# Masked cross-attention followed by a top-one routed mixture of experts

A Trainium2 kernel in raw Bass, and a series of changes to it. Each change is traced through the code, then its result is given.

The kernel runs eight batches through a software pipeline: iteration `i` from -2 to 9 prepares batch `A = i + 2`, works on masks and maxima for `M = i + 1`, scores batch `i`, finishes attention for `C = i - 1` and routes `R = i - 2`, each in eight steps `f`. The tensor queue does transposes and matmuls into eight PSUM banks, the scalar queue copies high parts and takes exponentials, the vector queue forms low parts, statistics and routing, and the pool queue handles powers and index movement. Operands are split into a high and a low part, and `three` sums three of the products. Tokens of the first six batches are sorted into 19 blocks and multiplied by one expert each through `TURN` and `PROD`; the last two batches go through all eight experts as sixteen dense units. Counting semaphores order everything across queues, and `link` makes the vector queue wait for its own instruction.

## The inputs

The reference program's inputs, by name, type and shape:

~~~text
x: float32 [8, 256, 256]
ctx_1024: float32 [8, 120, 256]
mask_SxS2_bk1: bool [256, 120]
mask_BxS2_bf0: bool [8, 120]
L0_xattn_Wq: float32 [256, 256]
L0_xattn_bq: float32 [256]
L0_xattn_Wk: float32 [256, 256]
L0_xattn_bk: float32 [256]
L0_xattn_Wv: float32 [256, 256]
L0_xattn_bv: float32 [256]
L0_xattn_Wo: float32 [256, 256]
L0_xattn_bo: float32 [256]
L0_ffn_router_w: float32 [256, 8]
L0_ffn_router_b: float32 [8]
L0_ffn_expert_w: float32 [8, 256, 256]
L0_ffn_expert_b: float32 [8, 256]
~~~

## The kernel

This version passes the check below. Parts that the changes do not touch are left out, as marked.

~~~python
from contextlib import ExitStack
import concourse.bass as bass
from concourse import mybir
F32 = mybir.dt.float32
F32R = mybir.dt.float32r
BF16 = mybir.dt.bfloat16
U8 = mybir.dt.uint8
U32 = mybir.dt.uint32
ALU = mybir.AluOpType
ACT = mybir.ActivationFunctionType
AX_X = mybir.AxisListType.X
P = 128
BIG = float(2 ** 100)
EPS = 1e-5
def xattn_moe_kernel(nc, x, ctx_in, attn_mask, key_mask, Wq, bq, Wk, bk, Wv, bv, Wo, bo,
                     router_w, router_b, expert_w, expert_b, out):
    B, T, D = x.shape
    S = ctx_in.shape[1]
    E = router_w.shape[1]
    H = 16
    DK = D // H
    SCALE = 1.0 / float(DK) ** 0.5
    KC = D // P
    TH = T // P
    HC = H // KC
    G = 4
    NF = H // 2
    NM = TH * H // G
    NT = B * TH
    SB = B - 2
    NS = SB * TH
    NB = NS + E - 1
    EP = E // 2
    NU = TH * EP
    HR = 4
    es = ExitStack()
    scr_h = nc.dram_tensor("sorted_h", [NB * P, D], F32).ap()
    scr_y = nc.dram_tensor("sorted_y", [NB * P, D], F32).ap()
    with es:
        def sb(name, shape, dt=F32):
            return es.enter_context(nc.sbuf_tensor(name, shape, dt))
        def sem(name):
            return es.enter_context(nc.semaphore(name))
# ... lines 44 to 66 left out
        XR = B
# ... lines 68 to 92 left out
        PR = 4
# ... lines 94 to 146 left out
        ps = [es.enter_context(nc.psum_tensor(f"ps{i}", [P, 512], F32)) for i in range(8)]
        TR, PJ, OV = ps[0], ps[1], ps[7]
        MX = [ps[2], ps[3]]
        ST = [ps[4], ps[5]]
        RT = ps[6]
        RTk = RT[:, :].rearrange("p (k t) -> p k t", k=KC)
        TRk = TR[:, :].rearrange("p (k t) -> p k t", k=KC)
        PJk = PJ[:, :].rearrange("p (k t) -> p k t", k=KC)
        OVg = OV[:, :].rearrange("p (g t) -> p g t", g=2)
        WB = [MX[0], MX[1], ST[0], ST[1]]
        S_ = {}
        def s(name):
            if name not in S_:
                S_[name] = sem(name)
            return S_[name]
        for n in ("d_w d_e d_bias d_z d_c0 d_c1 d_k0 d_k1 d_out d_sc "
                  "c_pool c_dve p_w p_dn v_dn a_T a_dT a_w v_w a_e v_e "
                  "g_r1 g_r2 p_xT p_q p_cT p_k p_v p_st p_pv p_mx p_T p_ot p_on p_op p_hT p_lg p_lt p_dT p_bs p_y "
                  "a_xH a_qH a_cH a_kH a_kb a_exp a_onH a_hH a_lg a_le "
                  "v_ve1 v_xn v_xL v_qL v_cL v_kL v_kbL v_va v_tb v_mx v_ov v_on v_rd v_onL v_x1 v_ve2 v_hn v_hL v_lc v_lg v_dsp v_acc v_y "
                  "a_ov g_xbo v_cum v_rk a_r v_r p_rk v_be v_idx p_bT a_bH v_bL p_by a_y v_fin "
                  "dve").split() + [f"d_x{b}" for b in range(B)] + [f"d_hb{i}" for i in range(HR)] + [f"d_gy{i}" for i in range(NS)] + [f"d_ys{i}" for i in range(HR)]:
            s(n)
        block = es.enter_context(nc.Block())
        ITER = range(-2, B + 2)
        MAXIMA = [[0, 1], [2], [3], [4], [5], [6], [7], []]
        def hidden_buf(b):
            return (xH, xL) if b == B - 1 else (hH, hL)
        def unit(u):
            b, n = SB + u // NU, u % NU
            return b, n // TH, n % TH, (ST[0], ST[1], MX[0], MX[1])[u % 4]
        TURN = [MX[0][:, 0:D], ST[0][:, 0:D]]
        PROD = [MX[1][:, 0:D], ST[1][:, 0:D]]
        @block.sync
        def _(sp):
            def load(b):
                sp.dma_start(xr[:, b, :, :], x[b].rearrange("(h p) d -> p h d", p=P)).then_inc(s(f"d_x{b}"), 16)
                if b >= 2:
                    sp.wait_ge(s("p_cT"), b - 1)
                sp.dma_start(ctxs[:, b % 2, :], ctx_in[b]).then_inc(s(f"d_c{b % 2}"), 16)
                if b >= 2:
                    sp.wait_ge(s("v_tb"), b - 1)
                sp.dma_start(kp8[:, b % 2, :], key_mask[b].partition_broadcast(P)).then_inc(s(f"d_k{b % 2}"), 16)
            load(0)
            for i, w in enumerate((Wq, Wk, Wv, Wo)):
                sp.dma_start(w_nat[:, i, :, :], w.rearrange("(k p) d -> p k d", p=P)).then_inc(s("d_w"), 16)
            sp.dma_start(bq_c[:, :], bq.rearrange("(m p) -> p m", p=P), allow_slow_non_contiguous=True).then_inc(s("d_bias"), 16)
            sp.dma_start(bk_c[:, :], bk.rearrange("(m p) -> p m", p=P), allow_slow_non_contiguous=True).then_inc(s("d_bias"), 16)
            sp.dma_start(am8[:, :, :], attn_mask.rearrange("(h p) s -> p h s", p=P)).then_inc(s("d_bias"), 16)
            sp.dma_start(bo_b[:, :], bo.partition_broadcast(P)).then_inc(s("d_bias"), 16)
            sp.dma_start(bv_b[:, :], bv.partition_broadcast(P)).then_inc(s("d_bias"), 16)
            sp.dma_start(rb_b[:, :], router_b.partition_broadcast(P)).then_inc(s("d_bias"), 16)
            sp.dma_start(eb[:, :], expert_b).then_inc(s("d_bias"), 16)
            sp.dma_start(r_nat[:, :, :], router_w.rearrange("(k p) e -> p k e", p=P)).then_inc(s("d_bias"), 16)
            load(1)
            sp.dma_start(e_nat[:, :, :], expert_w.rearrange("e (k p) d -> k p e d", p=P)[0]).then_inc(s("d_e"), 16)
            sp.wait_ge(s("c_dve"), 3)
            sp.dma_start(scr_h.rearrange("(p n) d -> p n d", p=P),
                         zer[:, :].unsqueeze(1).to_broadcast([P, NB, D])).then_inc(s("d_z"), 16)
            load(2)
            load(3)
            sp.wait_ge(s("v_e"), 1)
            sp.dma_start(e_nat[:, :, :], expert_w.rearrange("e (k p) d -> k p e d", p=P)[1]).then_inc(s("d_e"), 16)
            for b in range(4, B):
                load(b)
            def load_block(j):
                if j >= HR:
                    sp.wait_ge(s("p_bT"), j - HR + 1)
                sp.dma_start(hb[:, j % HR, :], scr_h[j * P:(j + 1) * P, :]).then_inc(s(f"d_hb{j % HR}"), 16)
            def store_block(j):
                sp.wait_ge(s("a_y"), j + 1)
                sp.dma_start(scr_y[j * P:(j + 1) * P, :], yb[:, j % HR, :]).then_inc(s(f"d_ys{j % HR}"), 16)
            sp.wait_ge(s("v_e"), KC)
            sp.wait_ge(s("d_sc"), 16 * NS)
            for j in range(HR):
                load_block(j)
            for j in range(NB):
                if j + HR < NB:
                    load_block(j + HR)
                store_block(j)
            for t in list(range(NS, NT)) + list(range(NS)):
                if t < NS:
                    sp.wait_ge(s("v_fin"), t + 1)
                else:
                    sp.wait_ge(s("v_dn"), (t // TH - SB) * NU + (EP - 1) * TH + t % TH + 1)
                sp.dma_start(out[t // TH, (t % TH) * P:(t % TH + 1) * P, :], xr[:, t // TH, t % TH, :]).then_inc(s("d_out"), 16)
            sp.wait_ge(s("d_out"), 16 * NT)
        @block.gpsimd
        def _(pool):
# ... lines 236 to 267 left out
            def rsqrt1(b):
                pool.wait_ge(s("v_ve1"), b + 1)
                if b >= 1:
                    pool.wait_ge(s("v_xn"), b)
                pool.tensor_tensor(rs1[:, :], ve1[:, :], mhalf[:, :], ALU.pow).then_inc(s("g_r1"), 1)
            def add_bo(b):
                pool.wait_ge(s("v_xn"), b + 1)
                pool.tensor_tensor(xr[:, b, :, :], xr[:, b, :, :], bo_b[:, :].unsqueeze(1).to_broadcast([P, TH, D]),
                                   ALU.add).then_inc(s("g_xbo"), 1)
            def rsqrt2(b):
                pool.wait_ge(s("v_ve2"), b + 1)
                if b >= 1:
                    pool.wait_ge(s("v_hn"), b)
                pool.tensor_tensor(rs2[:, :], ve2[:, :], mhalf[:, :], ALU.pow).then_inc(s("g_r2"), 1)
# ... lines 282 to 296 left out
            for i in ITER:
# ... lines 298 to 300 left out
                if 0 <= i - 1 < B:
                    rsqrt2(i - 1)
                if i - 2 == SB - 1:
                    scatter()
            gather()
        def dense(i, f):
            if i == B:
                n = [0, 1, 2, 3, 4, 5, 6, 7, NU]
                return range(n[f], n[f + 1])
            return range(0)
        def dense_sum(i, f):
            if i == B:
                n = [0, 0, 0, 0, 0, 2, 4, 6, NU][f:f + 2]
                return range(n[0], n[1])
            return range(0)
        def steps(i, f):
            if i == B + 1:
                return range(2 * f, 2 * f + 2)
            return range(0)
        STEPS_LEFT = range(2 * NF, NB + 1)
        DENSE_LEFT = range(NU, 2 * NU)
        RTb = RT[:, 0:KC * T // 2].bitcast(BF16).rearrange("p (c t) -> p c t", c=KC)
        @block.tensor
        def _(pe):
# ... lines 325 to 332 left out
            def three(out_ap, l, r):
                n = 0
                for k in range(KC):
                    for a, c in ((l[0], r[0]), (l[0], r[1]), (l[1], r[0])):
                        n += 1
                        t = pe.matmul(out_ap, a(k), c(k), start=(n == 1), stop=(n == 3 * KC))
                return t
            def turn4(src):
                for k in range(KC):
                    for h in range(TH):
                        t = pe.transpose(TRk[:, k, h * P:(h + 1) * P], src(h, k), identf[:, :])
                return t
            def a_ctx_turn(b):
                pe.wait_ge(s(f"d_c{b % 2}"), 16 * (b // 2 + 1))
                for k in range(KC):
                    t = pe.transpose(TR[:, k * S:(k + 1) * S], ctxs[:, b % 2, k * P:(k + 1) * P], identf[0:S, 0:S])
                t.then_inc(s("p_cT"), 1)
            def a_keys(b):
                pe.wait_ge(s("v_cL"), b + 1)
                for m in range(KC):
                    t = three(PJ[:, m * S:(m + 1) * S],
                              (lambda k: wH[:, 1, k, m * P:(m + 1) * P], lambda k: wL[:, 1, k, m * P:(m + 1) * P]),
                              (lambda k: cH[:, k, :], lambda k: cL[:, k, :]))
                t.then_inc(s("p_k"), 1)
            def a_values(b):
                t = three(TR[0:S, 0:D], (lambda k: cH[:, k, :], lambda k: cL[:, k, :]),
                          (lambda k: wH[:, 2, k, :], lambda k: wL[:, 2, k, :]))
                t.then_inc(s("p_v"), 1)
            def a_x_turn(b):
                pe.wait_ge(s("v_xn"), b + 1)
                turn4(lambda h, k: xn[:, h, k * P:(k + 1) * P]).then_inc(s("p_xT"), 1)
# ... lines 364 to 370 left out
            def mx(b, i):
# ... lines 372 to 377 left out
                if n >= 2:
                    pe.wait_ge(s("v_mx"), n - 1)
                o = MX[i % 2][:, 0:G * S]
                hd = c * HC + q * G
                pe.matmul(o, qH[:, b % 3, c, h * P:(h + 1) * P], kbH[:, b % 3, hd:hd + G, :], start=True, stop=False)
# ... lines 383 to 390 left out
            def st(b, f):
# ... lines 392 to 398 left out
                for j in range(2):
                    hd = 2 * f + j
                    c = hd // HC
                    o = ST[f % 2][0:S, j * T:(j + 1) * T]
                    pe.matmul(o, kbH[:, b % 3, hd, :], qH[:, b % 3, c, :], start=True, stop=False)
                    pe.matmul(o, kbL[:, b % 2, hd, :], qH[:, b % 3, c, :], start=False, stop=False)
# ... lines 405 to 407 left out
            def pv(b, g):
                pe.wait_ge(s("a_exp"), NF * b + 2 * g + 2)
                pe.wait_ge(s("v_va"), b + 1)
                if g % 2 == 0 and (b or g):
                    pe.wait_ge(s("a_ov"), 2 * b + g // 2)
                for j in range(G):
# ... lines 414 to 417 left out
            def c_out_turn(b):
                pe.wait_ge(s("a_ov"), 2 * b + 2)
                for h, bank in enumerate((TR, PJ)):
                    if h == 0:
                        read("v_va", b + 3)
                        read("v_hL", b - 1)
                    else:
                        read("v_kL", b + 3)
                    for g in range(H // G):
                        t = pe.transpose(bank[:, g * P:(g + 1) * P], ou[:, g, h * P:(h + 1) * P], identf[:, :])
                    t.then_inc(s("p_ot"), 1)
            def c_norm_turn(b):
                pe.wait_ge(s("v_on"), TH * (b + 1))
                turn4(lambda h, k: on[:, h, k * P:(k + 1) * P]).then_inc(s("p_on"), 1)
            def c_project(b):
                pe.wait_ge(s("v_onL"), b + 1)
                for h in range(TH):
                    t = three(PJk[:, h, :],
                              (lambda k: oH[:, k, h * P:(h + 1) * P], lambda k: oL[:, k, h * P:(h + 1) * P]),
                              (lambda k: wH[:, 3, k, :], lambda k: wL[:, 3, k, :]))
                t.then_inc(s("p_op"), 1)
            def c_hidden_turn(b):
                pe.wait_ge(s("v_hn"), b + 1)
                turn4(lambda h, k: hn[:, TH * b + h, k * P:(k + 1) * P]).then_inc(s("p_hT"), 1)
# ... lines 442 to 452 left out
            def r_gates_turn(b):
                pe.wait_ge(s("v_dsp"), b + 1)
                for h in range(TH):
                    t = pe.transpose(RT[0:E, h * P:(h + 1) * P], dsp[:, b % 2, h, :], identf[:, :])
                t.then_inc(s("p_dT"), 1)
            def r_bias(b):
                for h in range(TH):
                    t = pe.matmul(RTk[:, h, :], dT[:, h * P:(h + 1) * P], eb[:, :], start=True, stop=True)
                t.then_inc(s("p_bs"), 1)
            def r_ranks():
                n = NS * E
                pe.matmul(RT[:, 0:n], utri[:, :], oh[:, 0:NS, :], start=True, stop=False)
                pe.matmul(RT[:, 0:n], onesb[:, :], cum[:, 0:NS, :], start=False, stop=True)
                pe.matmul(RT[:, n:n + E], onesb[:, :], cum[:, NS, :], start=True, stop=True).then_inc(s("p_rk"), 1)
            experts = {}
            def block_step(j):
                if j < NB:
                    if j == 0:
                        pe.wait_ge(s("v_be"), 1)
                        pe.wait_ge(s("v_dn"), NU)
                    experts[j] = pe.value_load(be[0:1, j:j + 1], min_val=0, max_val=E - 1)
                    pe.wait_ge(s(f"d_hb{j % HR}"), 16 * (j // HR + 1))
                    if j >= 2:
                        pe.wait_ge(s("v_bL"), j - 1)
                    for k in range(KC):
                        t = pe.transpose(TURN[j % 2][:, k * P:(k + 1) * P], hb[:, j % HR, k * P:(k + 1) * P], identf[:, :])
                    t.then_inc(s("p_bT"), 1)
                if j >= 1:
                    m = j - 1
                    e = experts.pop(m)
                    pe.wait_ge(s("v_bL"), m + 1)
                    if m >= 2:
                        pe.wait_ge(s("a_y"), m - 1)
                    three(PROD[m % 2].rearrange("p (o d) -> p o d", o=1),
                          (lambda k: bH[:, m % 2, k, :], lambda k: bL[:, m % 2, k, :]),
                          (lambda k: eH[:, k, bass.ds(e, 1), :], lambda k: eL[:, k, bass.ds(e, 1), :])).then_inc(s("p_by"), 1)
            def dense_unit(u):
                b, p, h, bank = unit(u)
                if u == 0:
                    pe.wait_ge(s("v_e"), KC)
                if u % NU == 0:
                    pe.wait_ge(s("v_hL"), b + 1)
                if u == 0:
                    pe.wait_ge(s("a_exp"), NF * B)
                if u >= 4:
                    pe.wait_ge(s("v_dn"), u - 3)
                if u == NU:
                    pe.wait_ge(s("a_y"), NB)
                hi, lo = hidden_buf(b)
                three(bank[:, :].rearrange("p (e d) -> p e d", e=2),
                      (lambda k: hi[:, k, h * P:(h + 1) * P], lambda k: lo[:, k, h * P:(h + 1) * P]),
                      (lambda k: eH[:, k, 2 * p:2 * p + 2, :], lambda k: eL[:, k, 2 * p:2 * p + 2, :])).then_inc(s("p_dn"), 1)
            def read(name, b, per=1):
                if 0 <= b < B:
                    pe.wait_ge(s(name), per * (b + 1))
            a_ctx_turn(0)
            for i in ITER:
                A, M, C, R = i + 2, i + 1, i - 1, i - 2
                isA, isM, isS, isC, isR = (0 <= n < B for n in (A, M, i, C, R))
                for f in range(NF):
                    if isS and f:
                        st(i, f)
                    if isM:
                        for n in MAXIMA[f]:
                            mx(M, n)
                    if f == 0:
                        if isC:
                            pv(C, 3)
                        if isA:
                            read("v_x1", R)
                            read("v_qL", M)
# ... lines 524 to 528 left out
                    if f == 1:
                        if isA:
                            read("v_hL", R)
                            a_values(A)
# ... lines 533 to 538 left out
                    if f == 2:
                        if isC:
                            c_out_turn(C)
                        if isR:
                            r_turn(R)
                    if f == 3:
                        if isS:
                            pv(i, 0)
                        if isA:
                            read("v_va", A)
                            if isC:
                                pe.wait_ge(s("v_on"), TH * C + 1)
                            a_x_turn(A)
                    if f == 4:
                        if isC:
                            read("v_xL", A)
                            c_norm_turn(C)
                        if isA:
                            read("v_kL", A)
                            a_queries(A)
                    if f == 5:
                        if isS:
                            pv(i, 1)
                        if isC:
                            read("v_qL", A)
                            c_project(C)
                        if isR:
                            r_gates_turn(R)
                    if f == 6:
                        if i + 3 < B:
                            read("v_onL", C)
                            read("v_xL", A)
                            a_ctx_turn(i + 3)
                        if isR:
                            pe.wait_ge(s("a_dT"), R + 1)
                            if R == SB - 1:
                                r_ranks()
                                pe.wait_ge(s("v_rk"), 1)
                            r_bias(R)
                    if f == 7:
                        if isC:
                            read("v_cL", i + 3)
                            c_hidden_turn(C)
                        if isM:
                            read("v_acc", R)
                            turn_bias(M)
                        if isS:
                            pv(i, 2)
                    for u in dense(i, f):
                        dense_unit(u)
                    for j in steps(i, f):
                        block_step(j)
            for j in STEPS_LEFT:
                block_step(j)
            for u in DENSE_LEFT:
                dense_unit(u)
        @block.scalar
        def _(act):
            for i in range(4):
                act.wait_ge(s("p_w"), i + 1)
                act.activation(wH[:, i, :, :], WB[i][:, :], ACT.Copy).then_inc(s("a_w"), 1)
            def block_part(j):
                if j < NB:
                    act.wait_ge(s("p_bT"), j + 1)
                    if j >= 2:
                        act.wait_ge(s("p_by"), j - 1)
                    act.activation(bH[:, j % 2, :, :], TURN[j % 2], ACT.Copy).then_inc(s("a_bH"), 1)
                if j >= 1:
                    m = j - 1
                    act.wait_ge(s("p_by"), m + 1)
                    if m >= HR:
                        act.wait_ge(s(f"d_ys{m % HR}"), 16 * (m // HR))
                    act.activation(yb[:, m % HR, :], PROD[m % 2], ACT.Copy).then_inc(s("a_y"), 1)
            def exp(b, f):
                n = NF * b + f
                act.wait_ge(s("p_st"), n + 1)
                if n >= PR:
                    act.wait_ge(s("p_pv"), (n - PR) // 2 + 1)
                act.activation(pr[:, f % PR, :, :], ST[f % 2][0:S, :], ACT.Exp, scale=SCALE).then_inc(s("a_exp"), 1)
            def out_copy(b, half):
                act.wait_ge(s("p_pv"), 4 * b + 2 * half + 2)
                if b >= 1:
                    act.wait_ge(s("p_ot"), TH * b)
                act.activation(ou[:, 2 * half:2 * half + 2, :], OVg, ACT.Copy).then_inc(s("a_ov"), 1)
            def ctx_high(b):
                act.wait_ge(s("p_cT"), b + 1)
                if b >= 1:
                    act.wait_ge(s("p_v"), b)
                act.activation(cH[:, :, :], TR[:, 0:KC * S], ACT.Copy).then_inc(s("a_cH"), 1)
            def keys_high(b):
                act.wait_ge(s("p_k"), b + 1)
# ... lines 630 to 632 left out
                for m in range(KC):
                    act.activation(kH[:, m, :], PJ[:, m * S:(m + 1) * S], ACT.Identity,
                                   bias=bk_c[:, m:m + 1]).then_inc(s("a_kH"), 1)
            def keys_masked(b, n0, n1):
# ... lines 637 to 643 left out
                if n1 == H:
                    a.then_inc(s("a_kb"), 1)
            def x_high(b):
                act.wait_ge(s("p_xT"), b + 1)
                if b >= 1:
                    act.wait_ge(s("p_q"), b)
                act.activation(xH[:, :, :], TR[:, :], ACT.Copy).then_inc(s("a_xH"), 1)
            def queries_high(b):
                act.wait_ge(s("p_q"), b + 1)
# ... lines 653 to 655 left out
            def gate_exp(b):
                act.wait_ge(s("v_lc"), b + 1)
                act.activation(le[:, :, :], lc[:, :, :], ACT.Exp).then_inc(s("a_le"), 1)
            def norm_high(b):
                act.wait_ge(s("p_on"), b + 1)
                if b >= 1:
                    act.wait_ge(s("p_op"), b)
                act.activation(oH[:, :, :], TR[:, :], ACT.Copy).then_inc(s("a_onH"), 1)
            def hidden_high(b):
                act.wait_ge(s("p_hT"), b + 1)
                if b >= 1:
                    act.wait_ge(s("p_lg"), b)
                act.activation(hidden_buf(b)[0][:, :, :], TR[:, :], ACT.Copy).then_inc(s("a_hH"), 1)
            def bias_copy(b):
                act.wait_ge(s("p_T"), b + 1)
# ... lines 671 to 673 left out
            def gates_copy(b):
                act.wait_ge(s("p_dT"), b + 1)
                act.activation(dT[:, :], RT[0:E, 0:T], ACT.Copy).then_inc(s("a_dT"), 1)
            def logits_copy(b):
                act.wait_ge(s("p_lg"), b + 1)
                act.activation(lgT[:, :], RT[0:E, 0:T], ACT.Copy).then_inc(s("a_lg"), 1)
            act.wait_ge(s("d_bias"), 16 * 8)
            act.wait_ge(s("c_pool"), 19)
            ctx_high(0)
            MASKED = [0, 0, 3, 6, 9, 12, 15, H, H]
            for i in ITER:
                A, M, C, R = i + 2, i + 1, i - 1, i - 2
                isA, isM, isS, isC, isR = (0 <= n < B for n in (A, M, i, C, R))
                for f in range(NF):
                    if f == 0:
                        if isC:
                            out_copy(C, 1)
                        if isA:
                            keys_high(A)
                    if isS:
                        exp(i, f)
                    if f == 1 and isR:
                        logits_copy(R)
                    if f == 3:
                        if isR:
                            gate_exp(R)
                        if isA:
                            x_high(A)
                    if f == 4:
                        if isC:
                            norm_high(C)
                        if isA:
                            queries_high(A)
                    if f == 5:
                        if isS:
                            out_copy(i, 0)
                        if isR:
                            gates_copy(R)
                    if f == 6 and i + 3 < B:
                        ctx_high(i + 3)
                    if f == 7:
                        if isC:
                            hidden_high(C)
                        if isM:
                            bias_copy(M)
                    if isA and MASKED[f + 1] > MASKED[f]:
                        keys_masked(A, MASKED[f], MASKED[f + 1])
                    for j in steps(i, f):
                        block_part(j)
                if i == -1:
                    act.activation(rH[:, :, :], r_nat[:, :, :], ACT.Copy).then_inc(s("a_r"), 1)
                if i in (0, 2):
# ... lines 726 to 731 left out
        def _(v):
            cnt = [0]
            def link(ins):
                cnt[0] += 1
                ins.then_inc(s("dve"), 1)
                v.wait_ge(s("dve"), cnt[0])
# ... lines 738 to 754 left out
            def ln1_apply(b):
# ... lines 756 to 761 left out
                i.then_inc(s("v_xn"), 1)
            def ctx_low(bn):
                v.wait_ge(s("a_cH"), bn + 1)
                v.tensor_tensor(cL[:, :, :], TR[:, 0:KC * S].rearrange("p (k s) -> p k s", k=KC),
                                cH[:, :, :].bitcast(F32), ALU.subtract).then_inc(s("v_cL"), 1)
            def keys_values(bn):
                pn = bn % 3
                v.wait_ge(s("a_kH"), KC * (bn + 1))
                for m in range(KC):
                    i = v.scalar_tensor_tensor(out=kL[:, bn % 2, m, :], in0=PJ[:, m * S:(m + 1) * S],
                                               scalar=bk_c[:, m:m + 1], in1=kH[:, m, :].bitcast(F32),
                                               op0=ALU.add, op1=ALU.subtract)
                i.then_inc(s("v_kL"), 1)
                v.wait_ge(s("p_v"), bn + 1)
                if bn >= 3:
                    v.wait_ge(s("p_pv"), 4 * (bn - 2))
                v.tensor_tensor(va[:, pn, :, 0, :], TR[0:S, 0:D].rearrange("p (h d) -> p h d", h=H),
                                bv_b[0:S, :].rearrange("p (h d) -> p h d", h=H), ALU.add).then_inc(s("v_va"), 1)
            def keys_low(bn):
# ... lines 781 to 788 left out
            def mask_bias(bn):
                pn = bn % 2
                v.wait_ge(s(f"d_k{pn}"), 16 * (bn // 2 + 1))
                if bn >= 2:
                    v.wait_ge(s("p_T"), bn - 1)
                for c in range(KC):
                    i = v.scalar_tensor_tensor(out=tb[:, pn, :, c, 0:S],
                                               in0=kp8[:, pn, :].unsqueeze(1).to_broadcast([P, TH, S]),
                                               scalar=-BIG, in1=attnb[:, :, :], op0=ALU.mult, op1=ALU.add)
                i.then_inc(s("v_tb"), 1)
                v.wait_ge(s("v_tb"), bn + 1)
                link(v.tensor_reduce(mb[:, :], tb[:, pn, :, 0, 0:S], AX_X, ALU.max))
                link(v.tensor_scalar(mg[:, :], mb[:, :], -1.0, None, ALU.is_ge))
                link(v.reciprocal(mr[:, :], mg[:, :]))
                link(v.tensor_tensor(nanf[:, bn % 4, :], mg[:, :], mr[:, :], ALU.mult))
            def x_low(bn):
                v.wait_ge(s("a_xH"), bn + 1)
                v.tensor_tensor(xL[:, :, :], TRk, xH[:, :, :].bitcast(F32), ALU.subtract).then_inc(s("v_xL"), 1)
            def queries_low(bn):
                pn = bn % 3
                v.wait_ge(s("a_qH"), KC * (bn + 1))
                if bn >= 3:
                    v.wait_ge(s("p_st"), NF * (bn - 2))
                for m in range(KC):
                    i = v.scalar_tensor_tensor(out=qL[:, pn, m, :], in0=PJk[:, m, :], scalar=bq_c[:, m:m + 1],
                                               in1=qH[:, pn, m, :].bitcast(F32), op0=ALU.add, op1=ALU.subtract)
                i.then_inc(s("v_qL"), 1)
            def route_logits(b):
                v.wait_ge(s("p_lt"), b + 1)
                link(v.tensor_tensor(lg[:, :, :], RT[:, 0:TH * E].rearrange("p (h e) -> p h e", h=TH),
                                     rb_b[:, :].unsqueeze(1).to_broadcast([P, TH, E]), ALU.add))
                for h in range(TH):
                    i = v.max(mx8[:, h, :], lg[:, h, :])
                link(i)
                v.tensor_tensor(lc[:, :, :], lg[:, :, :], mx8[:, :, 0:1].to_broadcast([P, TH, E]),
                                ALU.subtract).then_inc(s("v_lc"), 1)
                for h in range(TH):
                    i = v.max_index(ix8[:, h, :], mx8[:, h, :], lg[:, h, :])
                link(i)
                link(v.tensor_copy(ixf[:, :], ix8[:, :, 0]))
            def route_choice(b):
                for h in range(TH):
                    i = v.tensor_scalar(oh[:, TH * b + h, :], iota8[:, :], ixf[:, h:h + 1], None, ALU.is_equal)
                link(i)
                if b < SB:
                    for h in range(TH):
                        t = TH * b + h
                        link(v.tensor_tensor(cum[:, t + 1, :], cum[:, t, :], oh[:, t, :], ALU.add))
                v.wait_ge(s("a_le"), b + 1)
                link(v.tensor_reduce(sm[:, :], le[:, :, :], AX_X, ALU.add))
                link(v.reciprocal(gts[:, TH * b:TH * b + TH], sm[:, :]))
                for h in range(TH):
                    i = v.tensor_scalar(dsp[:, b % 2, h, :], oh[:, TH * b + h, :], gts[:, TH * b + h:TH * b + h + 1], None, ALU.mult)
                i.then_inc(s("v_dsp"), 1)
            def add_bias(b):
                v.wait_ge(s("p_bs"), b + 1)
                v.tensor_tensor(xr[:, b, :, :], xr[:, b, :, :], RTk, ALU.add).then_inc(s("v_acc"), 1)
            def ranks_copy():
                v.wait_ge(s("p_rk"), 1)
                v.tensor_copy(tot[:, :], RT[:, NS * E:NS * E + E])
                v.tensor_copy(rk[:, :, :], RT[:, 0:NS * E].rearrange("p (t e) -> p t e", t=NS)).then_inc(s("v_rk"), 1)
            def places():
                v.wait_ge(s("v_rk"), 1)
                link(v.tensor_tensor(cmpn[:, :, :], tot[:, :].unsqueeze(2).to_broadcast([P, E, NS]),
                                     j128[:, :].unsqueeze(1).to_broadcast([P, E, NS]), ALU.is_gt))
                link(v.tensor_reduce(nblk[:, :], cmpn[:, :, :], AX_X, ALU.add))
                link(v.tensor_tensor(trin[:, :, :], tri8[:, :, :], nblk[:, :].unsqueeze(1).to_broadcast([P, E, E]), ALU.mult))
                link(v.tensor_reduce(sbk[:, :], trin[:, :, :], AX_X, ALU.add))
                v.tensor_scalar(base[:, :], sbk[:, :], float(P), None, ALU.mult)
                link(v.tensor_tensor(endb[:, :], sbk[:, :], nblk[:, :], ALU.add))
                link(v.tensor_tensor(rk2[:, :, :], rk[:, :, :], base[:, :].unsqueeze(1).to_broadcast([P, NS, E]), ALU.add))
                link(v.tensor_tensor(rk[:, :, :], rk2[:, :, :], oh[:, 0:NS, :], ALU.mult))
                link(v.tensor_reduce(slotf[:, :], rk[:, :, :], AX_X, ALU.add))
                v.tensor_copy(slot[:, :], slotf[:, :]).then_inc(s("v_idx"), 1)
                link(v.tensor_tensor(cmpb[:, :, :], endb[:, :].unsqueeze(1).to_broadcast([P, NB, E]),
                                     jblk[:, :].unsqueeze(2).to_broadcast([P, NB, E]), ALU.is_le))
                link(v.tensor_reduce(bef[:, :], cmpb[:, :, :], AX_X, ALU.add))
                v.tensor_scalar(be[:, :], bef[:, :], float(E - 1), None, ALU.min).then_inc(s("v_be"), 1)
            def maxima(b, i):
                h, c, q = i // 4, (i // 2) % 2, i % 2
                v.wait_ge(s("p_mx"), NM * b + i + 1)
                v.tensor_reduce(tb[:, b % 2, h, c, S + q * G:S + (q + 1) * G],
                                MX[i % 2][:, 0:G * S].rearrange("p (g s) -> p g s", g=G),
                                AX_X, ALU.max, negate=True).then_inc(s("v_mx"), 1)
            def normalise(b):
                if b >= 1:
                    v.wait_ge(s("p_on"), b)
                for h, bank in enumerate((TR, PJ)):
                    v.wait_ge(s("p_ot"), TH * b + h + 1)
                    o4 = bank[:, :].rearrange("p (n z d) -> p n z d", n=H, z=2)
                    link(v.reciprocal(rd[:, h, :], o4[:, :, 1, 0]))
                    link(v.tensor_scalar(rdn[:, h, :], rd[:, h, :], nanf[:, b % 4, h:h + 1], None, ALU.mult))
                    v.tensor_tensor(on[:, h, :].rearrange("p (n d) -> p n d", n=H), o4[:, :, 0, :],
                                    rdn[:, h, :].unsqueeze(2).to_broadcast([P, H, DK]),
                                    ALU.mult).then_inc(s("v_on"), 1)
            def norm_low(b):
                v.wait_ge(s("a_onH"), b + 1)
                v.tensor_tensor(oL[:, :, :], TRk, oH[:, :, :].bitcast(F32), ALU.subtract).then_inc(s("v_onL"), 1)
            def residual(b):
                v.wait_ge(s("p_op"), b + 1)
                v.wait_ge(s("g_xbo"), b + 1)
                v.tensor_tensor(xr[:, b, :, :], xr[:, b, :, :], PJk, ALU.add).then_inc(s("v_x1"), 1)
                v.wait_ge(s("v_x1"), b + 1)
                if b >= 1:
                    v.wait_ge(s("g_r2"), b)
                ln_stats(lambda h: xr[:, b, h, :], st2, mv2, ve2, "v_ve2")
            def hidden(b):
                v.wait_ge(s("g_r2"), b + 1)
                for h in range(TH):
                    ins = v.tensor_scalar(hn[:, TH * b + h, :], xr[:, b, h, :], mv2[:, h, 0:1], rs2[:, h:h + 1],
                                          ALU.subtract, ALU.mult)
                ins.then_inc(s("v_hn"), 1)
            def hidden_low(b):
                v.wait_ge(s("a_hH"), b + 1)
                hi, lo = hidden_buf(b)
                v.tensor_tensor(lo[:, :, :], TRk, hi[:, :, :].bitcast(F32), ALU.subtract).then_inc(s("v_hL"), 1)
            def block_part(j):
                if j < NB:
                    v.wait_ge(s("a_bH"), j + 1)
                    v.tensor_tensor(bL[:, j % 2, :, :], TURN[j % 2].rearrange("p (k t) -> p k t", k=KC),
                                    bH[:, j % 2, :, :].bitcast(F32), ALU.subtract).then_inc(s("v_bL"), 1)
            def dense_part(u):
                b, p, h, bank = unit(u)
                v.wait_ge(s("v_dsp"), b + 1)
                v.wait_ge(s("p_dn"), u + 1)
                for e in range(2):
                    i = v.scalar_tensor_tensor(out=xr[:, b, h, :], in0=bank[:, e * D:(e + 1) * D],
                                               scalar=dsp[:, b % 2, h, 2 * p + e:2 * p + e + 1],
                                               in1=xr[:, b, h, :], op0=ALU.mult, op1=ALU.add)
                    if e == 0:
                        link(i)
                i.then_inc(s("v_dn"), 1)
                v.wait_ge(s("v_dn"), u + 1)
            def finish(t):
                v.wait_ge(s(f"d_gy{t}"), 16)
                b, h = t // TH, t % TH
                v.scalar_tensor_tensor(out=xr[:, b, h, :], in0=gy[:, t, :], scalar=gts[:, t:t + 1],
                                       in1=xr[:, b, h, :], op0=ALU.mult, op1=ALU.add).then_inc(s("v_fin"), 1)
            ln1_stats(0)
            for i in range(4):
                v.wait_ge(s("a_w"), i + 1)
                v.tensor_tensor(wL[:, i, :, :], WB[i][:, :].rearrange("p (k d) -> p k d", k=KC),
                                wH[:, i, :, :].bitcast(F32), ALU.subtract).then_inc(s("v_w"), 1)
                if i == 0:
                    ln1_apply(0)
            v.wait_ge(s("d_bias"), 16 * 8)
            link(v.tensor_scalar(attnb[:, :, :], am8[:, :, :], -BIG, None, ALU.mult))
            ctx_low(0)
            for i in ITER:
                A, M, C, R = i + 2, i + 1, i - 1, i - 2
                isA, isM, isS, isC, isR = (0 <= n < B for n in (A, M, i, C, R))
                for f in range(NF):
                    if f == 0 and isR:
                        hidden_low(R)
                    if f == 4 and isA:
                        x_low(A)
                    if f == 5 and isC:
                        norm_low(C)
                    if isM:
                        for n in MAXIMA[f]:
                            maxima(M, n)
                    if f == 0 and isM:
                        keys_low(M)
                    if f == 1 and isA:
                        keys_values(A)
                        if A:
                            ln1_stats(A)
                    if f == 2:
                        if A and isA:
                            ln1_apply(A)
                        if isC:
                            normalise(C)
                    if f == 3 and isR:
                        route_logits(R)
                    if f == 4 and isR:
                        route_choice(R)
                    if f == 5 and isA:
                        queries_low(A)
                        mask_bias(A)
                    if f == 6:
                        if isC:
                            residual(C)
                        if R == SB - 1:
                            ranks_copy()
                    if f == 7:
                        if isR:
                            add_bias(R)
                            v.wait_ge(s("v_acc"), R + 1)
                        if isC:
                            hidden(C)
                        if i + 3 < B:
                            ctx_low(i + 3)
                        if R == SB - 1:
                            places()
                    for u in dense_sum(i, f):
                        dense_part(u)
                    for j in steps(i, f):
                        block_part(j)
                if i == -1:
                    v.wait_ge(s("a_r"), 1)
                    v.tensor_tensor(rL[:, :, :], r_nat[:, :, :], rH[:, :, :].bitcast(F32), ALU.subtract).then_inc(s("v_r"), 1)
                if i in (0, 2):
                    k = i // 2
                    v.wait_ge(s("a_e"), k + 1)
                    v.tensor_tensor(eL[:, k, :, :], e_nat[:, :, :], eH[:, k, :, :].bitcast(F32),
                                    ALU.subtract).then_inc(s("v_e"), 1)
            for j in STEPS_LEFT:
                block_part(j)
            for u in DENSE_LEFT:
                dense_part(u)
            for t in range(NS):
                finish(t)
_INS = ['x', 'ctx_1024', 'mask_SxS2_bk1', 'mask_BxS2_bf0', 'L0_xattn_Wq', 'L0_xattn_bq', 'L0_xattn_Wk',
        'L0_xattn_bk', 'L0_xattn_Wv', 'L0_xattn_bv', 'L0_xattn_Wo', 'L0_xattn_bo', 'L0_ffn_router_w',
        'L0_ffn_router_b', 'L0_ffn_expert_w', 'L0_ffn_expert_b']
_OUTS = [((8, 256, 256), 'float32')]
def kernel(**inputs):
# ... lines 1006 to 1011 left out
    for name in _INS:
        a = _np.ascontiguousarray(inputs[name])
        arrays[f"in_{name}_dram"] = a
        args.append(nc.dram_tensor(f"in_{name}_dram", a.shape, _mybir.dt.from_np(a.dtype), kind="ExternalInput").ap())
    for i, (shape, dtype) in enumerate(_OUTS):
        dt = _mybir.dt.from_np(_np.dtype(dtype))
        args.append(nc.dram_tensor(f"out_{i}_dram", shape, dt, kind="ExternalOutput").ap())
    xattn_moe_kernel(nc, *args)
    r = _run(nc, [arrays], core_ids=[0])
    return r.results[0]["out_0_dram"]
~~~

## The check

Each version is built for the chip and then run in the instruction-level simulator with its race detector on. The run must end, and the outputs must be finite and agree with the reference within bounds. A version can fail by a data race (a PSUM bank conflict among them), a semaphore race, a deadlock, NaN or inf, wrong values, a read of memory that it has not written, or a refusal by the build. The simulator fills memory that was never written with NaN and refuses most reads of bytes that still belong to an earlier tile.

## Change 1, to the kernel above

~~~diff
--- before.py
+++ after.py
@@ -496,7 +496,7 @@
                     pe.wait_ge(s("a_exp"), NF * B)
                 if u >= 4:
                     pe.wait_ge(s("v_dn"), u - 3)
-                if u == NU:
+                if u == NU + 2:
                     pe.wait_ge(s("a_y"), NB)
                 hi, lo = hidden_buf(b)
                 three(bank[:, :].rearrange("p (e d) -> p e d", e=2),
~~~

The tensor queue's wait for a_y to reach NB moves from dense unit NU to dense unit NU + 2, so units NU and NU + 1 are issued ahead of it. Two things are to be checked: whether every read of TURN[1] in ST[0] is complete before unit NU writes that bank, and whether the last copy out of PROD[1] in ST[1] is complete before unit NU + 1 writes it.

`TURN[1]` takes the odd blocks, the last being `j = 17` of `NB = 19`. The scalar queue reads it first, and the vector subtract waits for that read's `a_bH` before it raises `v_bL` to 18. `block_step(19)` has `m = 18` and waits `v_bL` for 19, so both reads of ST[0] are over when unit 8 writes that bank.

`PROD[1]` takes the odd `m`, the last being 17. Its copy is issued in the scalar queue's `block_part(18)`, after the `bH` copy, and raises `a_y` to 18. Ahead of the dense units the last tensor wait on that count is `pe.wait_ge(s("a_y"), m - 1)` in `block_step(19)`, which asks for 17. The `v_bL` wait for 19 needs only the `bH` copy of block 18, which stands in front of the `m = 17` copy.

`unit(9)` gives ST[1]. Its `v_dn` wait asks for 6, and `block_step(0)` already had 8; the wait for `a_y` 19 now stands at unit 10. Unit 9 therefore writes ST[1] with nothing ordering it behind the scalar read of block 17's product.

Verdict: it fails with a data race.

Result: the version failed with a data race.

~~~text
PsumBankConflict: PSUM bank conflict (core 0): PE WRITE(ps5) and the earlier Activation READ(ps5) both use PSUM bank 5, partitions 0-31, and nothing orders them: the earlier instruction is Activation instruction #348 and engine PE is only synchronized with Activation instructions through #347. Two engines may not access one 2048-byte PSUM bank within the same 32-partition quadrant at the same time, reads included and whether or not their bytes overlap (here partitions 0-127 on Activation and 0-127 on PE): the bank is one single-ported RAM per partition and the hardware does not arbitrate. On trn2 the NEFF runs to completion and NRT reports TRAINIUM_NC_ERROR_TYPE_PSUM_COLLISION (NRT_EXEC_COMPLETED_WITH_ERR, code 1004), a colliding read can return corrupted data and a colliding Activation or DVE write is mostly dropped; measured for every pairing of a PE write, an Activation read or write and a DVE read or write in one block, clean across quadrants and across banks. Order the two with a semaphore wait, or put them on different banks. (neuron-cc's scheduler fences such pairs, in a pass concourse does not run; Tile serializes the accesses to each PSUM bank.)
[cut]
~~~

## Change 2, to the kernel above

~~~diff
--- before.py
+++ after.py
@@ -942,8 +942,15 @@
                         hidden_low(R)
                     if f == 4 and isA:
                         x_low(A)
-                    if f == 5 and isC:
-                        norm_low(C)
+                    if f == 5:
+                        if isC:
+                            norm_low(C)
+                        if isA:
+                            queries_low(A)
+                    if f == 6 and isC:
+                        residual(C)
+                    if f == 6 and R == SB - 1:
+                        places()
                     if isM:
                         for n in MAXIMA[f]:
                             maxima(M, n)
@@ -962,15 +969,15 @@
                         route_logits(R)
                     if f == 4 and isR:
                         route_choice(R)
-                    if f == 5 and isA:
-                        queries_low(A)
+                    if f == (5 if i >= 0 else 2) and isA:
                         mask_bias(A)
-                    if f == 6:
-                        if isC:
-                            residual(C)
-                        if R == SB - 1:
-                            ranks_copy()
+                    if f == 5 and R == SB - 1:
+                        ranks_copy()
                     if f == 7:
+                        if i + 3 < B:
+                            ctx_low(i + 3)
+                        if isC:
+                            hidden(C)
                         if isR:
                             add_bias(R)
                             v.wait_ge(s("v_acc"), R + 1)
~~~

On the vector queue, queries_low, residual and ranks_copy are issued earlier, mask_bias earlier when i is negative, and calls of places, ctx_low and hidden are added. Two things are to be checked: whether places, ctx_low and hidden each run exactly once per intended use, and whether r_ranks can issue without anything the vector queue does after ranks_copy at f == 5.

The hunk adds `ctx_low(i + 3)` and `hidden(C)` above `add_bias`, and stops before the old calls, which remain below it. In iteration -2 both `C` and `R` are negative, so at `f == 7` the vector queue issues `ctx_low(1)` twice running. Each waits `a_cH` for 2 and writes all of `cL`; no other wait lies between, so the second write is unordered against the first. The values agree, but `v_cL` is then 3, the count `a_keys(2)` takes as proof of batch 2.

Two further faults come later. `hidden(C)` doubles from iteration 1. `places` runs at steps 6 and 7 of iteration 7, and its second pass adds `base` to an `rk` that already holds placed slots, so the indices it writes are wrong wherever `base` is not 0. The `cL` pair precedes both.

For `r_ranks`, iteration 7 has no `a_ctx_turn`. Its `a_dT` comes through `gates_copy(5)` from `r_gates_turn(5)`, behind `c_project(6)`, which needs `norm_low(6)`. That call and `route_choice(5)` both precede `ranks_copy`, so no circle closes; the doubled `cL` write decides.

Verdict: it fails with a data race.

Result: the version failed with a data race.

~~~text
RaceCondition: Single-core race (core 0)
WRITE(cL) without proper synchronization with prior op WRITE(cL) which is DVE instruction #29, but this WRITE is only synchronized with DVE instructions through #26.
Prior Instruction I-3863 : DVE TensorTensor wait:S[a_cH]>=2 out=[dt.float32r@cL_set:[[240, 128], [1, 240]]] in=[dt.float32@ps0_set:[[512, 128], [1, 240]], dt.float32@cH_set:[[240, 128], [1, 240]]] op=AluOpType.subtract  update:S[v_cL]++1
Current Instruction I-3865 : DVE TensorTensor wait:S[a_cH]>=2 out=[dt.float32r@cL_set:[[240, 128], [1, 240]]] in=[dt.float32@ps0_set:[[512, 128], [1, 240]], dt.float32@cH_set:[[240, 128], [1, 240]]] op=AluOpType.subtract  update:S[v_cL]++1
~~~

## Change 3, to the kernel above

~~~diff
--- before.py
+++ after.py
@@ -175,8 +175,8 @@
         def unit(u):
             b, n = SB + u // NU, u % NU
             return b, n // TH, n % TH, (ST[0], ST[1], MX[0], MX[1])[u % 4]
-        TURN = [MX[0][:, 0:D], ST[0][:, 0:D]]
-        PROD = [MX[1][:, 0:D], ST[1][:, 0:D]]
+        TURN = [MX[0][:, 0:D], MX[0][:, D:2 * D]]
+        PROD = [MX[1][:, 0:D], MX[1][:, D:2 * D]]
         @block.sync
         def _(sp):
             def load(b):
@@ -496,7 +496,7 @@
                     pe.wait_ge(s("a_exp"), NF * B)
                 if u >= 4:
                     pe.wait_ge(s("v_dn"), u - 3)
-                if u == NU:
+                if u == NU + 2:
                     pe.wait_ge(s("a_y"), NB)
                 hi, lo = hidden_buf(b)
                 three(bank[:, :].rearrange("p (e d) -> p e d", e=2),
@@ -909,7 +909,6 @@
                                     bH[:, j % 2, :, :].bitcast(F32), ALU.subtract).then_inc(s("v_bL"), 1)
             def dense_part(u):
                 b, p, h, bank = unit(u)
-                v.wait_ge(s("v_dsp"), b + 1)
                 v.wait_ge(s("p_dn"), u + 1)
                 for e in range(2):
                     i = v.scalar_tensor_tensor(out=xr[:, b, h, :], in0=bank[:, e * D:(e + 1) * D],
~~~

TURN becomes two halves of MX[0] and PROD two halves of MX[1], the a_y wait moves to unit NU + 2, and dense_part loses its v_dsp wait. Two things are to be checked: whether writes to one half of MX[0] or MX[1] leave the other half's data and readers undisturbed, and whether route_choice's writes to dsp are complete when dense_part reads them.

`TURN[0]` and `TURN[1]` now share bank MX[0]. `block_step(1)` transposes into the second half with no wait for the scalar copy of the first, since `v_bL` is awaited ahead of the transposes only from `j >= 2`. The other half's bytes survive, but the accesses to one bank are unordered. Block steps start in iteration 9, where `i == B + 1`.

The second place comes earlier. In iteration 8 at `f == 4`, `route_choice(6)` writes `dsp[:, 0, h, :]` for `h` 0 and 1, after its last `link`, and raises `v_dsp` to 7. `dense_sum` then issues `dense_part(0)`, which reads `dsp[:, 0, 0, 0:1]` as its scalar. Its remaining wait is `p_dn` for 1, and `dense_unit(0)` waits on `v_e`, `v_hL` and `a_exp`, none behind those writes. The read is unordered against the `h = 0` write.

The Trainium skill's page "VectorE: DVE Perf Modes" measures such a scalar stale directly behind its writer and fresh after one intervening instruction. The `h = 1` write intervenes, so this pair breaks the detector's rule alone; the shared MX[0] could harm a chip.

Verdict: it fails with a data race.

Result: the version failed with a data race.

~~~text
RaceCondition: Single-core race (core 0)
READ(dsp) without proper synchronization with prior op WRITE(dsp) which is DVE instruction #492, but this READ is only synchronized with DVE instructions through #491.
Prior Instruction I-4757 : DVE TensorScalarPtr wait:S[dve]>=166 out=[dt.float32@dsp_set:[[32, 128], [1, 8]]] in=[dt.bfloat16@oh_set+96:[[128, 128], [1, 8]], dt.float32@gts_set+12:[[16, 128], [1, 1]]] op0=AluOpType.mult reverse0=False op1=AluOpType.bypass reverse1=False apply_transpose=False is_tensor_scalar_addr=False is_scalar_tensor_tensor=False is_tensor_tensor_scan=False negate_second_output=False 
[cut]
~~~

## Change 4, to the kernel above

~~~diff
--- before.py
+++ after.py
@@ -942,8 +942,13 @@
                         hidden_low(R)
                     if f == 4 and isA:
                         x_low(A)
-                    if f == 5 and isC:
-                        norm_low(C)
+                    if f == 5:
+                        if isC:
+                            norm_low(C)
+                        if isA:
+                            queries_low(A)
+                    if f == 6 and isC:
+                        residual(C)
                     if isM:
                         for n in MAXIMA[f]:
                             maxima(M, n)
@@ -963,21 +968,17 @@
                     if f == 4 and isR:
                         route_choice(R)
                     if f == 5 and isA:
-                        queries_low(A)
                         mask_bias(A)
-                    if f == 6:
+                    if f == 6 and R == SB - 1:
+                        ranks_copy()
+                    if f == 7:
+                        if i + 3 < B:
+                            ctx_low(i + 3)
                         if isC:
-                            residual(C)
-                        if R == SB - 1:
-                            ranks_copy()
-                    if f == 7:
+                            hidden(C)
                         if isR:
                             add_bias(R)
                             v.wait_ge(s("v_acc"), R + 1)
-                        if isC:
-                            hidden(C)
-                        if i + 3 < B:
-                            ctx_low(i + 3)
                         if R == SB - 1:
                             places()
                     for u in dense_sum(i, f):
~~~

On the vector queue, norm_low still precedes maxima, queries_low and residual now precede it too, and ctx_low and hidden move ahead of add_bias. Two things are to be checked: whether the tensor queue can reach a_queries and c_project without the maxima now issued behind queries_low and residual, and whether ctx_low and hidden can finish without the add_bias now issued behind them.

`queries_low(A)` waits `a_qH`, raised by `queries_high(A)` from the `p_q` of `a_queries(A)` at tensor step 4. Ahead of that stands `mx(M, 5)`, whose `pe.wait_ge(s("v_mx"), n - 1)` leaves the newest maximum open and so reaches back to maximum 3, issued at vector step 2. `residual(C)` waits `p_op` from `c_project(C)` at tensor step 5, behind `mx(M, 6)`, which needs maximum 4 from vector step 3. `c_project` itself follows `v_qL` for `A` and `v_onL` for `C`, given by the two calls now ahead of maximum 6. Neither chain contains maximum 6 or 7.

`ctx_low(i + 3)` waits `a_cH` from `ctx_high(i + 3)`, fed by `a_ctx_turn(i + 3)`, which the tensor queue issues at step 6 before `r_bias(R)`. `hidden(C)` waits `g_r2` from `rsqrt2(C)`, fed by `residual(C)`. In the printed lines `v_acc` is awaited by the tensor queue only at step 7, after `c_hidden_turn(C)`, so neither call needs `add_bias`. `hidden` reads `xr` of batch `C` and `add_bias` writes batch `R = C - 1`. Each call still occurs once.

Verdict: it passes the check.

Result: the version passed the check.

## Change 5, to the kernel above

~~~diff
--- before.py
+++ after.py
@@ -175,8 +175,8 @@
         def unit(u):
             b, n = SB + u // NU, u % NU
             return b, n // TH, n % TH, (ST[0], ST[1], MX[0], MX[1])[u % 4]
-        TURN = [MX[0][:, 0:D], ST[0][:, 0:D]]
-        PROD = [MX[1][:, 0:D], ST[1][:, 0:D]]
+        TURN = [MX[0][:, 0:D], MX[0][:, D:2 * D]]
+        PROD = [MX[1][:, 0:D], MX[1][:, D:2 * D]]
         @block.sync
         def _(sp):
             def load(b):
@@ -496,7 +496,7 @@
                     pe.wait_ge(s("a_exp"), NF * B)
                 if u >= 4:
                     pe.wait_ge(s("v_dn"), u - 3)
-                if u == NU:
+                if u == NU + 2:
                     pe.wait_ge(s("a_y"), NB)
                 hi, lo = hidden_buf(b)
                 three(bank[:, :].rearrange("p (e d) -> p e d", e=2),
~~~

TURN becomes the two halves of MX[0] and PROD the two halves of MX[1], and the a_y wait moves from unit NU to unit NU + 2. Two things are to be checked: whether tensor writes to one half of MX[0] or MX[1] leave the other half's data and readers undisturbed, and whether ST[0] and ST[1] are free when units NU and NU + 1 write them.

`block_step(0)` transposes block 0 into the first half of MX[0] and raises `p_bT` to 1. That releases the scalar copy `act.activation(bH[:, j % 2, :, :], TURN[j % 2], ACT.Copy)`, which reads the same bank. `block_step(1)` then transposes into `MX[0][:, D:2 * D]`. It waits `d_hb1` for 16, but the `v_bL` wait ahead of its transposes applies only from `j >= 2`, so nothing places it behind the scalar read. The first half's bytes stay, yet the Trainium skill's page "PSUM — Partial Sum Buffer" counts a tensor write and a scalar read in one bank and quadrant as a collision, with disjoint columns too. The reader can receive wrong data.

`PROD` repeats this in MX[1]: `block_step(2)` forms `m = 1` without an `a_y` wait while the copy of `m = 0` may be reading. That step follows `block_step(1)`, so MX[0] is met first.

ST[0] and ST[1] were last used by dense units 4 and 5, and `block_step(0)` waited `v_dn` for 8, so units 8 and 9 find them free. Units 10 and 11 in MX stand behind `a_y` at 19. The second place holds.

Verdict: it fails with a data race.

Result: the version failed with a data race.

~~~text
PsumBankConflict: PSUM bank conflict (core 0): PE WRITE(ps2) and the earlier Activation READ(ps2) both use PSUM bank 2, partitions 0-31, and nothing orders them: the earlier instruction is Activation instruction #309 and engine PE is only synchronized with Activation instructions through #307. Two engines may not access one 2048-byte PSUM bank within the same 32-partition quadrant at the same time, reads included and whether or not their bytes overlap (here partitions 0-127 on Activation and 0-127 on PE): the bank is one single-ported RAM per partition and the hardware does not arbitrate. On trn2 the NEFF runs to completion and NRT reports TRAINIUM_NC_ERROR_TYPE_PSUM_COLLISION (NRT_EXEC_COMPLETED_WITH_ERR, code 1004), a colliding read can return corrupted data and a colliding Activation or DVE write is mostly dropped; measured for every pairing of a PE write, an Activation read or write and a DVE read or write in one block, clean across quadrants and across banks. Order the two with a semaphore wait, or put them on different banks. (neuron-cc's scheduler fences such pairs, in a pass concourse does not run; Tile serializes the accesses to each PSUM bank.)
[cut]
~~~

## Change 6, on top of change 4

~~~diff
--- before.py
+++ after.py
@@ -968,17 +968,21 @@
                     if f == 4 and isR:
                         route_choice(R)
                     if f == 5 and isA:
+                        queries_low(A)
                         mask_bias(A)
-                    if f == 6 and R == SB - 1:
-                        ranks_copy()
+                    if f == 6:
+                        if isC:
+                            residual(C)
+                        if R == SB - 1:
+                            ranks_copy()
                     if f == 7:
-                        if i + 3 < B:
-                            ctx_low(i + 3)
-                        if isC:
-                            hidden(C)
                         if isR:
                             add_bias(R)
                             v.wait_ge(s("v_acc"), R + 1)
+                        if isC:
+                            hidden(C)
+                        if i + 3 < B:
+                            ctx_low(i + 3)
                         if R == SB - 1:
                             places()
                     for u in dense_sum(i, f):
~~~

The vector queue gains a queries_low call before mask_bias and a residual call before ranks_copy, while hidden and ctx_low move behind add_bias. Two things are to be checked: whether each batch's xr receives the PJ projection exactly once, with v_x1 and v_ve2 counting batches, and whether v_qL rises once per batch so that PJ is not overwritten while queries_low reads it.

The version it starts from already calls `residual(C)` at `f == 6` ahead of the maxima, and that call stays. The added one runs `xr + PJk` again: the projection enters `xr` twice, and `v_x1` rises by 2 per batch. `C` first becomes valid in iteration 1, so this fault is not the earliest.

`queries_low(A)` likewise stays ahead of the maxima at `f == 5`, and a second call now precedes `mask_bias(A)`. In iteration -2, `A = 0` is valid and `M = -1` is not, so no maximum is issued and the two `queries_low(0)` calls are adjacent. Both wait `a_qH` for 2, both write `qL[:, 0, m, :]`, and the vector queue has no other wait between them: the second write is unordered against the first.

The equal values would survive, but the count does not. In iteration 1, `read("v_qL", A)` with `A = 3` asks for 4 ahead of `c_project(0)`, while the pairs for batches 0 to 2 have raised `v_qL` to 6. `c_project(0)` may overwrite PJ before `queries_low(3)` has read it.

Verdict: it fails with a data race.

Result: the version failed with a data race.

~~~text
RaceCondition: Single-core race (core 0)
WRITE(qL) without proper synchronization with prior op WRITE(qL) which is DVE instruction #21, but this WRITE is only synchronized with DVE instructions through #20.
Prior Instruction I-3848 : DVE TensorScalarPtr wait:S[a_qH]>=2 out=[dt.float32r@qL_set:[[1536, 128], [1, 256]]] in=[dt.float32@ps1_set:[[512, 128], [1, 256]], dt.float32@bq_c_set:[[2, 128], [1, 1]], dt.float32@qH_set:[[1536, 128], [1, 256]]] op0=AluOpType.add reverse0=False op1=AluOpType.subtract reverse1=False apply_transpose=False is_tensor_scalar_addr=False is_scalar_tensor_tensor=True is_tensor_tensor_scan=False negate_second_output=False 
[cut]
~~~

## Change 7, to the kernel above

~~~diff
--- before.py
+++ after.py
@@ -172,11 +172,12 @@
         MAXIMA = [[0, 1], [2], [3], [4], [5], [6], [7], []]
         def hidden_buf(b):
             return (xH, xL) if b == B - 1 else (hH, hL)
+        UB = [OV, ST[0], ST[1]] + [OV] * (NU - 3) + [(OV, PJ, TR)[n % 3] for n in range(NU)]
         def unit(u):
             b, n = SB + u // NU, u % NU
-            return b, n // TH, n % TH, (ST[0], ST[1], MX[0], MX[1])[u % 4]
-        TURN = [MX[0][:, 0:D], ST[0][:, 0:D]]
-        PROD = [MX[1][:, 0:D], ST[1][:, 0:D]]
+            return b, n // TH, n % TH, UB[u]
+        TURN = [MX[0][:, 0:D], MX[1][:, 0:D]]
+        PROD = [ST[0][:, 0:D], ST[1][:, 0:D]]
         @block.sync
         def _(sp):
             def load(b):
~~~

Dense units take their banks from a table UB over OV, ST[0], ST[1], PJ and TR, while TURN becomes MX[0] and MX[1] and PROD becomes ST[0] and ST[1]. Two things are to be checked: whether the v_dn waits in dense_unit cover each reuse of a bank under UB, and whether out_copy has finished reading OV before unit 0 writes it.

`UB` gives OV to unit 0, ST[0] and ST[1] to units 1 and 2, then OV to units 3 to 7. `dense_unit` waits `v_dn` only from `u >= 4`, and then for `u - 3`, which suits a reuse distance of four. Unit 3 at tensor step 3 of iteration 8 rewrites OV with no `v_dn` wait, while `dense_part(0)` is issued at vector step 4. That is a fault, three steps after unit 0.

Unit 0 is issued at `f == 0` of iteration 8, after `pv(C, 3)` with `C = 7`, whose output `out_copy(7, 1)` copies from OV. That scalar copy waits `p_pv` for `4 * 7 + 2 + 2 = 32`, so it can only begin once that product is done. Unit 0 waits `v_e`, `v_hL` for 7 and `a_exp` for 64. The 64th `exp` is at scalar step 7 of iteration 7, and `hidden_high(6)` behind `v_hL` is at that same step; both precede `out_copy(7, 1)`.

No `a_ov` wait stands between. Unit 0's matmuls write all of OV while the scalar queue may still be reading batch 7's attention output there.

Verdict: it fails with a data race.

Result: the version failed with a data race.

~~~text
PsumBankConflict: PSUM bank conflict (core 0): PE WRITE(ps7) and the earlier Activation READ(ps7) both use PSUM bank 7, partitions 0-31, and nothing orders them: the earlier instruction is Activation instruction #303 and engine PE is only synchronized with Activation instructions through #302. Two engines may not access one 2048-byte PSUM bank within the same 32-partition quadrant at the same time, reads included and whether or not their bytes overlap (here partitions 0-127 on Activation and 0-127 on PE): the bank is one single-ported RAM per partition and the hardware does not arbitrate. On trn2 the NEFF runs to completion and NRT reports TRAINIUM_NC_ERROR_TYPE_PSUM_COLLISION (NRT_EXEC_COMPLETED_WITH_ERR, code 1004), a colliding read can return corrupted data and a colliding Activation or DVE write is mostly dropped; measured for every pairing of a PE write, an Activation read or write and a DVE read or write in one block, clean across quadrants and across banks. Order the two with a semaphore wait, or put them on different banks. (neuron-cc's scheduler fences such pairs, in a pass concourse does not run; Tile serializes the accesses to each PSUM bank.)
[cut]
~~~

## Change 8, to the kernel above

~~~diff
--- before.py
+++ after.py
@@ -963,14 +963,14 @@
                     if f == 4 and isR:
                         route_choice(R)
                     if f == 5 and isA:
-                        queries_low(A)
                         mask_bias(A)
-                    if f == 6:
+                    if f == 6 and R == SB - 1:
+                        ranks_copy()
+                    if f == 7:
+                        if i + 3 < B:
+                            ctx_low(i + 3)
                         if isC:
-                            residual(C)
-                        if R == SB - 1:
-                            ranks_copy()
-                    if f == 7:
+                            hidden(C)
                         if isR:
                             add_bias(R)
                             v.wait_ge(s("v_acc"), R + 1)
~~~

On the vector queue, the queries_low call at f == 5 and the residual call at f == 6 are removed, and ctx_low and hidden calls are added ahead of add_bias. Two things are to be checked: whether v_qL and v_x1 still receive the increments that the tensor queue's waits require, and whether v_hn and v_cL rise exactly once per batch.

The kernel's only calls of `queries_low` and `residual` are the two removed, so `v_qL` and `v_x1` stay at 0. The tensor queue's first printed wait on either is `read("v_qL", M)` at `f == 0` of iteration -1, where `M = 0` asks for 1 and never gets it. In iteration -2, `M = -1` skips that read, and the `v_qL` read at `f == 5` sits under `isC`, which is false. So the tensor queue passes iteration -2 and issues `a_ctx_turn(1)` at step 6, which feeds `ctx_high(1)`.

At `f == 7` the added `ctx_low(i + 3)` stands above `add_bias`, and the old call below it remains. In iteration -2, `isC` and `isR` are false, so `ctx_low(1)` is issued twice in succession. Both wait `a_cH` for 2, which `ctx_high(1)` supplies, and both write `cL` with no other wait between. The second write is unordered against the first, and `v_cL` rises by 2 for one batch.

This happens in iteration -2, ahead of the stall in iteration -1, so the race is met before the deadlock. The doubled `hidden(C)` could only start in iteration 1.

Verdict: it fails with a data race.

Result: the version failed with a data race.

~~~text
RaceCondition: Single-core race (core 0)
WRITE(cL) without proper synchronization with prior op WRITE(cL) which is DVE instruction #27, but this WRITE is only synchronized with DVE instructions through #26.
Prior Instruction I-3860 : DVE TensorTensor wait:S[a_cH]>=2 out=[dt.float32r@cL_set:[[240, 128], [1, 240]]] in=[dt.float32@ps0_set:[[512, 128], [1, 240]], dt.float32@cH_set:[[240, 128], [1, 240]]] op=AluOpType.subtract  update:S[v_cL]++1
Current Instruction I-3862 : DVE TensorTensor wait:S[a_cH]>=2 out=[dt.float32r@cL_set:[[240, 128], [1, 240]]] in=[dt.float32@ps0_set:[[512, 128], [1, 240]], dt.float32@cH_set:[[240, 128], [1, 240]]] op=AluOpType.subtract  update:S[v_cL]++1
~~~
